# A change to a kernel

A Trainium2 kernel in Tile for eight cores. Each change is traced through the code before it is run; then its result is given, and at the end why.

## The inputs

From the reference program:

~~~python
kernel_name = 'mk_xattn_ffn_d1_seqx_r4_beda4d'
~~~

The reference program's inputs, by name, type and shape, before any split over the cores:

~~~text
x: bfloat16 [4, 512, 512]
ctx_1024: bfloat16 [4, 512, 256]
fside_BxSx2_0: bfloat16 [4, 512, 2]
L0_xattn_Wq: bfloat16 [512, 512]
L0_xattn_Wkv: bfloat16 [256, 1024]
L0_xattn_Wout: bfloat16 [512, 512]
L0_xattn_bout: bfloat16 [512]
L0_ffn_w1: bfloat16 [2048, 512]
L0_ffn_w2: bfloat16 [512, 2048]
L0_ffn_gamma: bfloat16 [512]
~~~

## The kernel

This version passes the check below.

~~~python
from contextlib import ExitStack
import ml_dtypes
import numpy as np
import concourse.bass as bass
import concourse.tile as tile
from concourse import mybir
from concourse.libnrt import PhysicalAddress, get_dma_mask_from_physical
F32 = mybir.dt.float32
F16 = mybir.dt.float16
BF = mybir.dt.bfloat16
ALU = mybir.AluOpType
ACT = mybir.ActivationFunctionType
AX = mybir.AxisListType
ENG = mybir.EngineType
MAGIC = 12582912.0
LIMIT = 240.0 * 240.0
GROUPS = [list(range(8))]
def input_shard_spec():
    b = ("core_a", "core_b")
    e = ("core_a", "core_b", "hbm")
    return {
        "x": (b, "hbm", None),
        "ctx_1024": (b, None, None),
        "fside_BxSx2_0": (b, None, None),
        "L0_ffn_w1": (e, None),
        "L0_ffn_w2": (None, e),
    }
def _consts():
    row = np.arange(128)
    bf = ml_dtypes.bfloat16
    f32c = np.zeros((128, 32), np.float32)
    f32c[:, 0:8] = np.tile(10000.0 ** (-np.arange(4) / 4.0) / (2 * np.pi), 2)[None, :]
    f32c[:, 8:12] = (row // 16 % 4)[:, None] == np.arange(4)[None, :]
    f32c[:, 12:20] = (row // 16)[:, None] == np.arange(8)[None, :]
    f32c[:, 20] = 1e-11
    f32c[:, 21] = np.log(1e-5 / 127.0)
    sel = np.zeros((16, 2, 128), np.float32)
    d = row % 16
    sel[8 + d // 2, 0, row] = 1.0
    sel[d // 2, 1, row] = np.where(d % 2 == 0, -1.0, 1.0)
    both = np.concatenate([f32c, np.eye(128).astype(bf).view(np.float32)], axis=1)
    return both, sel.reshape(16, 256).astype(bf)
def kernel(tc, ins, outs):
    nc = tc.nc
    x, ctx, pos = ins["x"], ins["ctx_1024"], ins["fside_BxSx2_0"]
    Wq, Wkv, Wout = ins["L0_xattn_Wq"], ins["L0_xattn_Wkv"], ins["L0_xattn_Wout"]
    bout, w1, w2, gamma = ins["L0_xattn_bout"], ins["L0_ffn_w1"], ins["L0_ffn_w2"], ins["L0_ffn_gamma"]
    out = outs[0]
    f32c, selc = _consts()
    seld = nc.inline_tensor(selc, name="selc")
    f32d = nc.inline_tensor(f32c, name="f32c")
    V, P, S, T = nc.vector, nc.gpsimd, nc.scalar, nc.tensor
    with (
        tc.tile_pool(name="sb", bufs=1) as sb,
        tc.tile_pool(name="wk", bufs=2) as wk,
        tc.psum_pool(name="psq", bufs=2) as psq,
        tc.psum_pool(name="psu", bufs=1) as psu,
        tc.psum_pool(name="psm", bufs=1) as psm,
        ExitStack() as order_,
    ):
        every = {ENG.Activation, ENG.Pool, ENG.SP, ENG.DVE, ENG.PE}
        order_.enter_context(tc.manual_schedule(engines=every))
        def sbt(shape, dt, name):
            return sb.tile(shape, dt, name=name)
        once = {}
        def sb1(shape, dt, name):
            if name not in once:
                once[name] = sbt(shape, dt, name)
            return once[name]
        M = psm.tile([128, 512], F32, name="M")
        MK = [psm.tile([128, 512], F32, name=f"MK{i}") for i in range(2)]
        Ub = psu.tile([128, 512], F32, name="Ub")
        def mh(i, dt, n):
            return M[:, 256 * i : 256 * i + 256].bitcast(dt)[:, 0:n]
        ident16 = sbt([128, 128], F16, "ident16")
        both = sbt([128, 96], F32, "both")
        cst, ident = both[:, 0:32], both[:, 32:96].bitcast(BF)
        sel = sbt([16, 256], BF, "sel")
        pos6 = sbt([128, 6, 2], BF, "pos6")
        xt = sbt([128, 2, 512], BF, "xt")
        ct = sbt([128, 4, 256], BF, "ct")
        wq = [sbt([128, 4, 256], BF, f"wq{i}") for i in range(2)]
        wk_ = [sbt([128, 2, 256], BF, f"wk_{i}") for i in range(2)]
        wv = sbt([128, 2, 512], BF, "wv")
        wo = sbt([128, 4, 512], BF, "wo")
        w1s = sbt([128, 2, 512], BF, "w1s")
        w2s = sbt([128, 4, 256], BF, "w2s")
        gam = sbt([128, 512], BF, "gam")
        bob = sbt([128, 512], BF, "bob")
        xb = sbt([128, 2, 512], BF, "xb")
        wkvv = Wkv.rearrange("(c p) f -> p c f", p=128)
        wqv = Wq.rearrange("(c p) f -> p c f", p=128)
        S.dma_start(out=pos6[:, 0:4, :], in_=pos[0].rearrange("(p t) c -> p t c", t=4))
        pid = S.partition_id()
        S.dma_start(out=pos6[:, 4:6, :], in_=pos[0, bass.ds((pid % 2) * 256, 256), :].rearrange("(p t) c -> p t c", t=2))
        D = nc.sync.dma_start
        D(out=xt[:], in_=x[0].rearrange("(p t) f -> p t f", t=2))
        D(out=both[:], in_=f32d[:, :])
        D(out=ct[:], in_=ctx[0].rearrange("(p t) f -> p t f", t=4))
        D(out=sel[:], in_=seld[:, :])
        D(out=wk_[0][:], in_=wkvv[:, :, 0:256])
        D(out=wq[0][:], in_=wqv[:, :, 0:256])
        D(out=wv[:], in_=wkvv[:, :, 512:1024])
        D(out=wk_[1][:], in_=wkvv[:, :, 256:512])
        D(out=wq[1][:], in_=wqv[:, :, 256:512])
        D(out=w1s[:], in_=w1.rearrange("(c p) f -> p c f", p=128))
        D(out=w2s[:], in_=w2.rearrange("(c p) f -> p c f", p=128))
        D(out=wo[:], in_=Wout.rearrange("(c p) f -> p c f", p=128))
        D(out=bob[:], in_=bout[:].partition_broadcast(128))
        D(out=gam[:], in_=gamma[:].partition_broadcast(128))
        one = sbt([128, 1], F32, "one")
        blk = sbt([128, 8], BF, "blk")
        junk = sbt([128, 512], BF, "junk")
        vaug = sbt([128, 4, 32, 18], BF, "vaug")
        onesf = sbt([128, 128], F32, "onesf")
        maskb = sbt([128, 8, 128], BF, "maskb")
        warm = sbt([128, 512], BF, "warm")
        V.memset(warm[:], 0.0)
        V.memset(one[:], 0.0)
        V.memset(vaug[:, :, :, 16], 1.0)
        V.memset(onesf[:], 1.0)
        S.activation(junk[:, 0:1], one[:], ACT.Sin)
        for _ in range(7):
            T.matmul(Ub[:], lhsT=warm[:, 0:128], rhs=warm[:], start=True, stop=True)
        st = sbt([128, 2, 6], F32, "st")
        mv = sbt([128, 2, 2], F32, "mv")
        I32 = mybir.dt.int32
        def rsqrt_steps(y, hv, var, eps, half=0.5):
            tmp = sb1([128, 2], F32, "rsqrt")[:, 0 : y.free_size()]
            yield V.tensor_scalar(hv, var, eps, half, ALU.add, ALU.mult)
            yield V.tensor_scalar(y.bitcast(I32), hv.bitcast(I32), -0.5, float(0x5F3759DF - 2**22), ALU.mult, ALU.add)
            for _ in range(2):
                yield V.tensor_tensor(tmp, y, y, ALU.mult)
                yield V.tensor_tensor(tmp, tmp, hv, ALU.mult)
                yield V.scalar_tensor_tensor(y, tmp, 1.5, y, ALU.subtract, ALU.mult)
        def rsqrt(*a):
            for _ in rsqrt_steps(*a):
                pass
        hv = sbt([128, 2], F32, "hv")
        ys = sbt([128, 2], F32, "ys")
        xc = sbt([128, 2, 512], BF, "xc")
        turns = sbt([128, 6, 2, 8], F32, "turns")
        rnd = sbt([128, 6, 2, 8], F32, "rnd")
        tab = sbt([128, 6, 16], BF, "tab")
        def angles(lo, hi):
            n = hi - lo
            P.tensor_tensor(turns[:, lo:hi, 0, :].rearrange("p t (c j) -> p t c j", c=2), pos6[:, lo:hi, :].unsqueeze(3).to_broadcast([128, n, 2, 4]),
                            cst[:, 0:8].rearrange("p (c j) -> p c j", c=2).unsqueeze(1).to_broadcast([128, n, 2, 4]), ALU.mult)
            P.tensor_scalar(turns[:, lo:hi, 1, :], turns[:, lo:hi, 0, :], 0.25, None, ALU.add)
            tf, rf = (a[:, lo:hi].rearrange("p t s d -> p (t s d)") for a in (turns, rnd))
            P.tensor_scalar(rf, tf, MAGIC, MAGIC, ALU.add, ALU.subtract)
            P.tensor_tensor(rf, tf, rf, ALU.subtract)
        def sine(lo, hi):
            S.activation(tab[:, lo:hi].rearrange("p t d -> p (t d)"), rnd[:, lo:hi].rearrange("p t s d -> p (t s d)"), ACT.Sin, scale=2 * np.pi)
        def center(t):
            V.tensor_scalar(xc[:, t, :], xt[:, t, :], mv[:, t, 0:1], None, ALU.subtract)
        for t in range(2):
            V.bn_stats(st[:, t, :], xt[:, t, :])
        for t in range(2):
            V.bn_aggr(mv[:, t, :], st[:, t, :])
        angles(0, 4)
        angles(4, 6)
        rstd = rsqrt_steps(ys[:], hv[:], mv[:, :, 1], 1e-5)
        wks = [sbt([128, 2, 128], BF, "wks0")]
        wqs = [sbt([128, 4, 128], BF, "wqs0")]
        def swap(dst, src, g0, g1):
            a, b = 128 * (g0 % 2), 128 * (g0 % 2) + 128 * (g1 - g0)
            for i in range(2):
                P.tensor_copy(dst[g0 // 2][:, :, a + i : b : 2], src[g0 // 2][:, :, a + 1 - i : b : 2])
        kTa = sbt([128, 4, 512], BF, "kTa")
        qTa = sbt([128, 4, 256], BF, "qTa")
        qma = sbt([128, 32, 256], BF, "qma")
        kT = [kTa[:, g, :] for g in range(4)]
        qT = [qTa[:, g, :] for g in range(4)]
        qm = [qma[:, 8 * g : 8 * g + 8, :] for g in range(4)]
        def mul(nm, g, p, tb, s, n):
            hold[nm, g, s] = wk.tile([128, n], BF, name=f"m{nm}{s}")
            V.tensor_tensor(hold[nm, g, s][:], p, tb[:, s, :], ALU.mult)
        def kp(g, s, c0=0, c1=2):
            w = (wk_, wks)[s][g // 2]
            for c in range(c0, c1):
                T.matmul(MK[s][:], lhsT=w[:, c, 128 * (g % 2) : 128 * (g % 2) + 128], rhs=cT[:, c, :], start=c == 0, stop=c == 1)
        def km(g, s):
            mul("k", g, MK[s][:], tabk, s, 512)
        def ka(g):
            V.tensor_tensor(kT[g], hold["k", g, 0][:], hold["k", g, 1][:], ALU.add)
        def qp(g, s):
            w = (wq, wqs)[s][g // 2]
            for c in range(4):
                T.matmul(M[:, 256 * s : 256 * s + 256], lhsT=w[:, c, 128 * (g % 2) : 128 * (g % 2) + 128], rhs=xT[:, c, :], start=c == 0, stop=c == 3)
        def qm_(g, s):
            mul("q", g, M[:, 256 * s : 256 * s + 256], tabq, s, 256)
        def qa(g):
            V.tensor_tensor(qT[g], hold["q", g, 0][:], hold["q", g, 1][:], ALU.add)
        def mask(g, t, h0=0, h1=8, E=V):
            E.tensor_tensor(qm[g][:, h0:h1, 128 * t : 128 * t + 128],
                            qT[g][:, 128 * t : 128 * t + 128].unsqueeze(1).to_broadcast([128, h1 - h0, 128]), maskb[:, h0:h1, :], ALU.mult)
        hold, vps = {}, {}
        pairs = [i ^ 1 for i in range(32)]
        def kpc(g, c):
            T.matmul(MK[0][:], lhsT=wk_[g // 2][:, c, 128 * (g % 2) : 128 * (g % 2) + 128], rhs=cT[:, c, :], start=c == 0, stop=c == 1)
        def qpc(g, c0, c1):
            for c in range(c0, c1):
                T.matmul(M[:, 0:256], lhsT=wq[g // 2][:, c, 128 * (g % 2) : 128 * (g % 2) + 128], rhs=xT[:, c, :], start=c == 0, stop=c == 3)
        def kmul(g, s):
            mul("k", g, MK[0][:], tabk, s, 512)
        def qmul(g, s):
            mul("q", g, M[:, 0:256], tabq, s, 256)
        def shuf(nm, g, n):
            hold[nm, g, 2] = wk.tile([128, n], BF, name=f"m{nm}2")
            V.stream_shuffle(hold[nm, g, 2][:].bitcast(I32), hold[nm, g, 1][:].bitcast(I32), pairs)
        def sub(nm, g, dst):
            V.tensor_tensor(dst[g], hold[nm, g, 0][:], hold[nm, g, 2][:], ALU.subtract)
        def vp(t, a):
            for c in range(2):
                T.matmul(a, lhsT=cT[:, c, 128 * t : 128 * t + 128], rhs=wv[:, c, :], start=c == 0, stop=c == 1)
            vps[t] = a
        def vev(t, E):
            E(vaug[:, t, :, 0:16], vps[t].rearrange("p (h d) -> p h d", d=16))
        Lt, Pt, U = {}, {}, {}
        order = [(0, 0), (1, 0), (0, 1), (1, 1), (0, 2), (0, 3), (1, 2), (1, 3)]
        steps = [(t, g, kt) for t, g in order for kt in range(4)]
        def qk(s):
            t, g, kt = steps[s]
            L = psq.tile([128, 2, 512], F32, name="L")
            for i in range(2):
                T.matmul(L[:, i, :], lhsT=kT[g][:, 128 * kt : 128 * kt + 128],
                         rhs=qm[g][:, 4 * i : 4 * i + 4, 128 * t : 128 * t + 128], start=True, stop=True)
            Lt[s] = L
        def ex(s):
            p = wk.tile([128, 8, 128], BF, name="Pt", bufs=3)
            S.activation(p[:].rearrange("p h q -> p (h q)"), Lt[s][:].rearrange("p a b -> p (a b)"), ACT.Exp, scale=0.25)
            Pt[s] = p
        def av(s):
            t, g, kt = steps[s]
            if kt == 0:
                U[t, g] = (MK[1], Ub)[s // 4 % 2][:, 0:136].rearrange("p (h d) -> p h d", d=17)
            for h in range(8):
                T.matmul(U[t, g][:, h, :], lhsT=Pt[s][:, h, :], rhs=vaug[:, kt, 8 * g + h, 0:17],
                         start=(kt == 0 and h == 0), stop=kt == 3, skip_group_check=True)
        an = sbt([128, 2, 512], BF, "an")
        aT = sbt([128, 4, 256], BF, "aT")
        def norm(t, g):
            u = U[t, g]
            rc = wk.tile([128, 8], F32, name="rc")
            V.reciprocal(rc[:], u[:, :, 16])
            V.tensor_tensor(an[:, t, 128 * g : 128 * g + 128].rearrange("p (h d) -> p h d", d=16), u[:, :, 0:16],
                            rc[:].unsqueeze(2).to_broadcast([128, 8, 16]), ALU.mult)
        def atr(t, g0, g1):
            bank = {(0, 2): MK[1], (0, 3): Ub, (1, 3): Ub}.get((t, g0))
            if bank is not None and g1 == g0 + 1:
                pt = bank[:, 136:200].bitcast(BF).rearrange("p (g q) -> p g q", g=1)
            else:
                pt = mh(1, BF, 128 * (g1 - g0)).rearrange("p (g q) -> p g q", q=128)
            for g in range(g0, g1):
                T.transpose(pt[:, g - g0, :], an[:, t, 128 * g : 128 * g + 128], ident[:])
            hold["a", t, g0] = pt
        def aev(t, g0, g1):
            V.tensor_copy(aT[:, g0:g1, 128 * t : 128 * t + 128], hold["a", t, g0])
        sqk = sbt([128, 4, 512], BF, "sqk")
        sqq = sbt([128, 4, 256], BF, "sqq")
        flag = sbt([1, 1], mybir.dt.int32, "flag")
        def sq(g):
            P.tensor_tensor(sqk[:, g, :], kT[g], kT[g], ALU.mult)
            P.tensor_tensor(sqq[:, g, :], qT[g], qT[g], ALU.mult)
        mx = sbt([128, 2], BF, "mx")
        mx2 = sbt([1, 2], F32, "mx2")
        def bound(i):
            if type(i) is tuple:
                for g in i:
                    for t in range(6):
                        src = sqk[:, g, 128 * t : 128 * t + 128] if t < 4 else sqq[:, g, 128 * (t - 4) : 128 * (t - 3)]
                        o = 272 + 32 * t + 8 * g
                        T.matmul(MK[1][:, o : o + 8], lhsT=src, rhs=blk[:], start=True, stop=True)
            elif i == 1:
                V.tensor_reduce(mx[:, 0:1], MK[1][:, 272:400], AX.X, ALU.max)
                V.tensor_reduce(mx[:, 1:2], MK[1][:, 400:464], AX.X, ALU.max)
            elif i == 2:
                pt = mh(1, BF, 256)
                for j in range(2):
                    T.transpose(pt[0:1, 128 * j : 128 * j + 128], mx[:, j : j + 1], ident[:])
            else:
                V.tensor_reduce(mx2[:], mh(1, BF, 256)[0:1, :].rearrange("p (j q) -> p j q", j=2), AX.X, ALU.max)
                V.tensor_scalar(flag[:], mx2[:, 0:1], mx2[:, 1:2], LIMIT, ALU.mult, ALU.is_le)
        def with_max():
            fq = wk.tile([128, 256], BF, name="fq")
            fk = wk.tile([128, 512], BF, name="fk")
            fv = wk.tile([128, 4, 16], BF, name="fv")
            with tc.For_i(0, 32, 1) as h:
                V.tensor_copy(fq[:], qma[:, bass.ds(h, 1), :].rearrange("p o q -> p (o q)"))
                V.tensor_copy(fk[:], kTa[:, bass.ds(h // 8, 1), :].rearrange("p o k -> p (o k)"))
                V.tensor_copy(fv[:], vaug[:, :, bass.ds(h, 1), 0:16].rearrange("p k o d -> p k (o d)"))
                for t in range(2):
                    l = MK[0]
                    T.matmul(l[:], lhsT=fq[:, 128 * t : 128 * t + 128], rhs=fk[:], start=True, stop=True)
                    nm = wk.tile([128, 1], F32, name="fnm")
                    sm = wk.tile([128, 1], F32, name="fsm")
                    rs = wk.tile([128, 1], F32, name="frs")
                    V.tensor_reduce(nm[:], l[:], AX.X, ALU.max)
                    V.tensor_scalar(nm[:], nm[:], -0.25, None, ALU.mult)
                    p = wk.tile([128, 512], BF, name="fp")
                    pT = wk.tile([128, 512], BF, name="fpT")
                    S.activation(p[:], l[:], ACT.Exp, bias=nm[:], scale=0.25, accum_out=sm[:])
                    pt = MK[1][:].bitcast(BF)[:, 0:512]
                    for k in range(4):
                        T.transpose(pt[:, 128 * k : 128 * k + 128], p[:, 128 * k : 128 * k + 128], ident[:])
                    V.tensor_copy(pT[:], pt)
                    u = M[:, 0:16]
                    for k in range(4):
                        T.matmul(u, lhsT=pT[:, 128 * k : 128 * k + 128], rhs=fv[:, k, :], start=k == 0, stop=k == 3)
                    V.reciprocal(rs[:], sm[:])
                    V.tensor_scalar(an[:, t, bass.ds(h * 16, 16)], u, rs[:], None, ALU.mult)
        W = {}
        ab = sbt([128, 2], F32, "ab")
        I16 = mybir.dt.int16
        wab = sbt([128, 2, 1024], BF, "wab")
        ones2 = sbt([128, 1], BF, "ones2")
        def wabs(i):
            w = (w1s if i == 0 else w2s)[:].rearrange("p a b -> p (a b)")
            V.tensor_scalar(wab[:, i, :].bitcast(I16), w.bitcast(I16), 0x7FFF, None, ALU.bitwise_and)
        def wsum(i):
            for j in range(8):
                T.matmul(M[:, 480 + i : 481 + i], lhsT=wab[:, i, 128 * j : 128 * j + 128], rhs=ones2[:], start=j == 0, stop=j == 7)
        def wkeep():
            V.tensor_copy(ab[:], M[:, 480:482])
        def wgather():
            aball = sbt([128, 8, 2], F32, "aball")
            with tc.collective(replica_groups=GROUPS, shared_outs=[aball[:]], sems=1) as cc:
                (recv,) = cc.sems
                inc = cc.remote_dma_broadcast_einops(aball[:], ab[:], remote_sem=recv, repeat="R p f -> S p R f")
                cc.wait_inc(recv, inc, acquire=[aball[:]])
            W["aball"] = aball
        mean = sbt([128, 2], F32, "mean")
        mean127 = sbt([128, 2], F32, "mean127")
        sc = sbt([128, 2], F32, "sc")
        lim = sbt([128, 2, 2], F32, "lim")
        part = sbt([128, 2], F32, "part")
        def wpart():
            V.tensor_reduce(part[:], W["aball"][:].rearrange("p r f -> p f r"), AX.X, ALU.add)
        def wtot():
            T.matmul(MK[1][:, 480:482], lhsT=onesf[:], rhs=part[:], start=True, stop=True)
        def wscale():
            V.tensor_scalar(mean[:], MK[1][:, 480:482], 1.0 / (2048 * 512), 1e-5, ALU.mult, ALU.max)
            V.reciprocal(sc[:], mean[:])
            for j, f in enumerate((1.25, -1.25)):
                V.tensor_scalar(lim[:, j, :], mean[:], f, None, ALU.mult)
            V.tensor_scalar(mean127[:], mean[:], 1.0 / 127.0, None, ALU.mult)
        def wclip(i):
            w = (w1s if i == 0 else w2s)[:].rearrange("p a b -> p (a b)")
            W["c", i] = wk.tile([128, 1024], BF, name="wc")
            V.tensor_scalar(W["c", i][:], w, lim[:, 0, i : i + 1], lim[:, 1, i : i + 1], ALU.min, ALU.max)
        def wround(i):
            W["r", i] = wk.tile([128, 1024], F16, name="wr")
            V.tensor_scalar(W["r", i][:], W["c", i][:], sc[:, i : i + 1], 1536.0, ALU.mult, ALU.add)
            W["t", i] = sbt([128, 1024], BF, f"wt{i}")
        def wtr(i, h):
            pt = M[:, 0:256].bitcast(F16)
            r = W["r", i]
            for j in range(4):
                if i == 0:
                    c, o = 2 * h + j // 2, j % 2
                    src = r[:, 512 * o + 128 * c : 512 * o + 128 * c + 128]
                else:
                    src = r[:, 256 * j + 128 * h : 256 * j + 128 * h + 128]
                T.transpose(pt[:, 128 * j : 128 * j + 128], src, ident16[:])
        def wev(i, h):
            pt = M[:, 0:256].bitcast(F16)
            V.tensor_scalar(W["t", i][:, 512 * h : 512 * h + 512], pt, 1536.0, None, ALU.subtract)
        def wsend(i):
            ev = sbt([128, 8, 1024], BF, f"wt{i}all")
            with tc.collective(replica_groups=GROUPS, shared_outs=[ev[:]], sems=1) as cc:
                (recv,) = cc.sems
                inc = cc.remote_dma_broadcast_einops(ev[:], W["t", i][:], remote_sem=recv, repeat="R p f -> S p R f")
                cc.wait_inc(recv, inc, acquire=[ev[:]])
            W["all", i] = ev
        y2 = [sbt([128, 512], BF, f"y2{t}") for t in range(2)]
        F = {}
        def wouta(t):
            a = MK[t][:]
            T.matmul(a[:], lhsT=ident[:], rhs=xb[:, t, :], start=True, stop=False)
            F["y1p", t] = a
        def woutb(t, g):
            T.matmul(F["y1p", t][:], lhsT=aT[:, g, 128 * t : 128 * t + 128], rhs=wo[:, g, :], start=False, stop=g == 3 or (t, g) == (1, 1), skip_group_check=t == 1 and g >= 2)
        def ln2a(t):
            a = F["y1p", t]
            F["y1", t] = sb1([128, 512], F32, f"y1_{t}")
            s6 = sb1([128, 6], F32, f"s6{t}")
            m2 = sb1([128, 2], F32, f"m2v{t}")
            lv = sb1([128, 1], F32, f"lv{t}")
            sinv = sb1([128, 1], F32, f"sinv{t}")
            V.bn_stats(s6[:], a[:])
            V.bn_aggr(m2[:], s6[:])
            F["ln", t] = m2, lv, sinv
        def ln2s(t):
            m2, lv, sinv = F["ln", t]
            S.activation(lv[:], m2[:, 1:2], ACT.Ln, bias=cst[:, 20:21], scale=1.0 + 1e-6)
            S.activation(sinv[:], lv[:], ACT.Exp, scale=-0.5)
            if t == 0:
                return
            es = sb1([128, 1], F32, f"es{t}")
            S.activation(es[:], lv[:], ACT.Exp, scale=0.5, bias=cst[:, 21:22])
            F["es", t] = es
        def ln2g(t):
            a, m2 = F["y1p", t], F["ln", t][0]
            gz = sb1([128, 512], F32, f"gz{t}")
            am = sb1([128, 1], F32, f"am{t}")
            V.scalar_tensor_tensor(gz[:], a[:], m2[:, 0:1], gam[:], ALU.subtract, ALU.mult)
            V.tensor_reduce(am[:], gz[:], AX.X, ALU.max, apply_absolute_value=True)
            F["gz", t] = gz, am
        def ln2r(t):
            (gz, am), sinv = F["gz", t], F["ln", t][2]
            A = sb1([128, 1], F32, f"A{t}")
            rA = sb1([128, 1], F32, f"rA{t}")
            dq = sb1([128, 1], F32, f"dq{t}")
            V.tensor_scalar(A[:], am[:], sinv[:], 1e-5, ALU.mult, ALU.max)
            V.reciprocal(rA[:], A[:])
            V.scalar_tensor_tensor(rA[:], rA[:], 127.0, sinv[:], ALU.mult, ALU.mult)
            F["A", t] = A, rA, dq
        def ln2q(t):
            gz, (A, rA, dq) = F["gz", t][0], F["A", t]
            zq = sb1([128, 512], F16, f"zq{t}")
            V.tensor_scalar(zq[:], gz[:], rA[:], 1536.0, ALU.mult, ALU.add)
            F["zq", t], F["dq", t] = zq, dq
        def ln2d(t):
            V.tensor_scalar(F["dq", t][:], F["A", t][0][:], mean127[:, 0:1], None, ALU.mult)
        def ln2f(t):
            (gz, am), sinv = F["gz", t], F["ln", t][2]
            A = sb1([128, 1], F32, f"A{t}")
            rA = sb1([128, 1], F32, f"rA{t}")
            dq = sb1([128, 1], F32, f"dq{t}")
            zq = sb1([128, 512], F16, f"zq{t}")
            V.tensor_scalar(A[:], am[:], 1.0 / 127.0, F["es", t][:], ALU.mult, ALU.max)
            V.reciprocal(rA[:], A[:])
            for h in range(2):
                V.tensor_scalar(zq[:, 256 * h : 256 * h + 256], gz[:, 256 * h : 256 * h + 256], rA[:], 1536.0, ALU.mult, ALU.add)
            V.tensor_scalar(dq[:], A[:], sinv[:], mean[:, 0:1], ALU.mult, ALU.mult)
            F["zq", t], F["dq", t] = zq, dq
        def ztr2(t):
            for h, bank in enumerate((M, Ub)):
                zp = bank[:, 256:384].bitcast(F16).rearrange("p (c q) -> p c q", c=2)
                for c in range(2):
                    T.transpose(zp[:, c, :], F["zq", t][:, 128 * (2 * h + c) : 128 * (2 * h + c) + 128], ident16[:])
                F["zp", t, h] = zp
        def y1keep(t):
            S.copy(F["y1", t][:], F["y1p", t])
        def ztr(t):
            F["zp", t] = mh(1, F16, 512).rearrange("p (c q) -> p c q", c=4)
            for c in range(4):
                T.transpose(F["zp", t][:, c, :], F["zq", t][:, 128 * c : 128 * c + 128], ident16[:])
        def zev(t):
            zT = sb1([128, 4, 128], BF, f"zT{t}")
            if t == 0:
                V.tensor_scalar(zT[:], F["zp", t], 1536.0, None, ALU.subtract)
            else:
                for h in range(2):
                    V.tensor_scalar(zT[:, 2 * h : 2 * h + 2, :], F["zp", t, h], 1536.0, None, ALU.subtract)
            F["zT", t] = zT
            F["hh", t] = sb1([128, 2048], BF, f"hh{t}")
            F["hm", t] = sb1([128, 4], F32, f"hm{t}")
            F["hq", t] = sb1([128, 2048], F16, f"hq{t}")
            F["hT", t] = sb1([128, 16, 128], BF, f"hT{t}")
        def ffn1(t, b, c0=0, c1=4):
            w1v = W["all", 0][:].rearrange("p r (c o) -> p r c o", c=4)
            if b % 2 == 0 and ("hp", t, b // 2) not in F:
                F["hp", t, b // 2] = psq.tile([128, 2, 512], F32, name="hp", tag="L")
            for c in range(c0, c1):
                T.matmul(F["hp", t, b // 2][:, b % 2, :], lhsT=F["zT", t][:, c, :], rhs=w1v[:, 2 * b : 2 * b + 2, c, :], start=c == 0, stop=c == 3)
        def hpiece(t, b):
            return F["hh", t][:, 512 * b : 512 * b + 512]
        def gelu(t, b):
            S.activation(hpiece(t, b), F["hp", t, b // 2][:, b % 2, :], ACT.Gelu, scale=F["dq", t][:])
        def hred(t, i):
            V.tensor_reduce(F["hm", t][:, i : i + 1], hpiece(t, i), AX.X, ALU.max, apply_absolute_value=True)
        def hscale(t):
            hm = F["hm", t]
            A2 = sbt([128, 1], F32, f"A2{t}")
            rA2 = sbt([128, 1], F32, f"rA2{t}")
            dq2 = sbt([128, 1], F32, f"dq2{t}")
            V.tensor_reduce(A2[:], hm[:], AX.X, ALU.max)
            V.tensor_scalar(A2[:], A2[:], 1.0 / 127.0, 1e-5 / 127.0, ALU.mult, ALU.max)
            V.reciprocal(rA2[:], A2[:])
            for b in (2, 3, 0, 1):
                V.tensor_scalar(F["hq", t][:, 512 * b : 512 * b + 512], hpiece(t, b), rA2[:], 1536.0, ALU.mult, ALU.add)
            V.tensor_scalar(dq2[:], A2[:], mean[:, 1:2], None, ALU.mult)
            F["dq2", t] = dq2
        def htr(t, j):
            pt = F["pth", t, j] = MK[j][:].bitcast(F16).rearrange("p (c q) -> p c q", q=128)
            for c in range(8):
                o = 128 * (8 * j + c)
                T.transpose(pt[:, c, :], F["hq", t][:, o : o + 128], ident16[:])
        def hev(t, j, c0=0, c1=8):
            src, dst = F["pth", t, j][:, c0:c1, :], F["hT", t][:, 8 * j + c0 : 8 * j + c1, :]
            if j == 0:
                S.activation(dst, src, ACT.Copy, bias=-1536.0)
            else:
                V.tensor_scalar(dst, src, 1536.0, None, ALU.subtract)
        def ffn2(acc, t, c0, c1, lo=0, hi=512):
            w2v = W["all", 1][:].rearrange("p r (c o) -> p r c o", c=2)
            for i in range(c0, c1):
                c = (i + 8) % 16
                T.matmul(acc, lhsT=F["hT", t][:, c, :], rhs=w2v[:, c // 2, c % 2, lo:hi], start=i == 0, stop=i == 15)
        def yout(acc, t, lo=0, hi=512):
            V.scalar_tensor_tensor(y2[t][:, lo:hi], acc, F["dq2", t][:], F["y1", t][:, lo:hi], ALU.mult, ALU.add)
        pieces = [(0, 0, 256), (0, 256, 512), (1, 0, 256), (1, 256, 512)]
        gall = [sbt([128, 8, hi - lo], BF, f"gall{i}") for i, (t, lo, hi) in enumerate(pieces)]
        def to_rank0(arm):
            base = arm.logical - arm.logical % 8
            pas = [p for p in map(PhysicalAddress.from_phys, range(arm.pa.phys // 8 * 8, arm.pa.phys // 8 * 8 + 8))]
            rank = {p.to_logical() - base: p for p in pas}
            return arm.logical % 8, rank, lambda r: get_dma_mask_from_physical(rank[r].phys, rank[0].phys)
        ov = out[:].flatten_outer_dims().rearrange("(r p t) f -> p r t f", r=8, t=2)
        def send(cc, i):
            t, lo, hi = pieces[i]
            whole, slot, src = gall[i][:], lambda r: gall[i][:, r, :], y2[t][:, lo:hi]
            for arm in tc.SwitchCoreId([ENG.Pool, ENG.SP], n=128):
                me, rank, mask = to_rank0(arm)
                if me == 0:
                    cc.wait_entry_barrier(synchronizes=[whole])
                    cc.wait_inc(cc.sems[i], sum(mask(r).bit_count() for r in range(1, 8)), acquire=[whole])
                    D(out=ov[:, 0, t, lo:hi], in_=y2[t][:, lo:hi])
                    D(out=ov[:, 1:8, t, lo:hi], in_=gall[i][:, 1:8])
                else:
                    cc.remote_dma(slot(me), src, remote_sem=cc.sems[i], pid=rank[0].pnc, routing_id=rank[0].rid, dma_engine_mask=mask(me))
        vc = V.tensor_copy
        cT = sbt([128, 2, 512], BF, "cT")
        xT = sbt([128, 4, 256], BF, "xT")
        tabT = sbt([16, 6, 128], BF, "tabT")
        tabk = sbt([128, 2, 512], BF, "tabk")
        tabq = sbt([128, 2, 256], BF, "tabq")
        tabr = sbt([128, 2, 16], BF, "tabr")
        ptk = psq.tile([128, 2, 512], F32, name="ptab", tag="L")
        pc = psq.tile([128, 2, 512], F32, name="ptc", tag="L")
        px = [a.bitcast(BF)[:, 0:512].rearrange("p (c q) -> p c q", c=4) for a in (Ub[:], pc[:, 0, :])]
        pcb = [a[:].bitcast(BF)[:, 0:512] for a in (M, MK[1])]
        ptt = ptk[:, 0, :].bitcast(BF)[0:16, 0:512].rearrange("p (t k) -> p t k", t=4)
        pttq = pc[:, 0, :].bitcast(BF)[0:16, 0:256].rearrange("p (t k) -> p t k", t=2)
        ptq = pc[:, 0, :].rearrange("p (s q) -> p s q", s=2)
        swap(wks, wk_, 0, 1)
        swap(wqs, wq, 0, 1)
        P.tensor_copy(maskb[:], cst[:, 12:20].unsqueeze(2).to_broadcast([128, 8, 128]))
        P.tensor_copy(blk[:], cst[:, 12:20])
        P.tensor_copy(ident16[:], ident[:])
        P.memset(ones2[:], 1.0)
        for t in range(2):
            P.tensor_tensor(xb[:, t, :], xt[:, t, :], bob[:], ALU.add)
        sine(0, 4)
        def ctr(c):
            for t in range(4):
                T.transpose(pcb[c][:, 128 * t : 128 * t + 128], ct[:, t, 128 * c : 128 * c + 128], ident[:])
        def xtr(t):
            for c in range(4):
                T.transpose(px[t][:, c, :], xc[:, t, 128 * c : 128 * c + 128], ident[:])
        for t in range(2):
            center(t)
        ctr(0)
        ctr(1)
        xtr(0)
        for t in range(4):
            T.transpose(ptt[:, t, :], tab[:, t, :], ident[:])
        xtr(1)
        S.copy(cT[:, 0, :], pcb[0])
        for _ in range(3):
            next(rstd)
        vc(cT[:, 1, :], pcb[1])
        next(rstd)
        vc(tabT[:, 0:4, :], ptt)
        kp(0, 0, 0, 1)
        for s in range(2):
            T.matmul(ptk[:, s, :], lhsT=sel[:, 128 * s : 128 * s + 128], rhs=tabT[:, 0:4, :], start=True, stop=True)
        S.copy(xT[:, :, 0:128], px[0])
        sine(4, 6)
        kp(0, 0, 1, 2)
        vp(0, Ub[:])
        kp(0, 1)
        next(rstd)
        vc(xT[:, :, 128:256], px[1])
        for s in range(2):
            S.copy(tabk[:, s, :], ptk[:, s, :])
        vev(0, S.copy)
        for _ in rstd:
            pass
        for t in range(2):
            V.tensor_scalar(tabr[:, t, :], tab[:, 4 + t, :], ys[:, t : t + 1], None, ALU.mult)
        km(0, 0)
        for t in range(2):
            T.transpose(pttq[:, t, :], tabr[:, t, :], ident[:])
        qp(0, 0)
        vc(tabT[:, 4:6, :], pttq)
        for s in range(2):
            T.matmul(ptq[:, s, :], lhsT=sel[:, 128 * s : 128 * s + 128], rhs=tabT[:, 4:6, :], start=True, stop=True)
        qp(0, 1)
        S.copy(tabq[:], ptq)
        S.preload_act_table_set("natural_log_exp_and_others")
        km(0, 1)
        ka(0)
        va = psq.tile([128, 2, 512], F32, name="va", tag="L")
        vp(1, va[:, 0, :])
        vp(2, MK[0][:])
        vp(3, Ub[:])
        vev(1, S.copy)
        mq = [wk.tile([128, 256], BF, name=f"mq{s}") for s in range(2)]
        for t in range(2):
            o = slice(128 * t, 128 * t + 128)
            for s in range(2):
                V.tensor_tensor(mq[s][:, o], M[:, 256 * s + 128 * t : 256 * s + 128 * t + 128], tabq[:, s, o], ALU.mult)
            V.tensor_tensor(qT[0][:, o], mq[0][:, o], mq[1][:, o], ALU.add)
            if t == 0:
                mask(0, 0, 0, 4)
                mask(0, 0, 4, 8)
                for k in range(2, 4):
                    vev(k, vc)
        qk(0)
        qk(1)
        mask(0, 1)
        L = lambda f, *a: (lambda: f(*a))
        def rope(nm, g):
            f, n, dst = (kmul, 512, kT) if nm == "k" else (qmul, 256, qT)
            f(g, 1)
            f(g, 0)
            shuf(nm, g, n)
            sub(nm, g, dst)
        tasks = {}
        def task(name, eng, dur, fn, deps=(), at=0, bank=None, opens=None, closes=False):
            tasks[name] = (eng, dur, fn, list(deps), at, bank, opens, closes)
        def rope_tasks(g, at):
            for c in range(2):
                task(f"kp{g}{c}", "PE", 0.27, L(kpc, g, c), [f"kp{g}{c - 1}"] if c else [f"km{g - 1}"] if g > 1 else [], at + c, "MK0", "MK0", c == 1)
            task(f"km{g}", "V", 1.2, lambda: (kmul(g, 1), kmul(g, 0)), [f"kp{g}1"], at, "MK0")
            task(f"kr{g}", "V", 0.8, lambda: (shuf("k", g, 512), sub("k", g, kT)), [f"km{g}"], at)
            for c in range(2):
                task(f"qp{g}{c}", "PE", 0.27, L(qpc, g, 2 * c, 2 * c + 2), [f"qp{g}{c - 1}"] if c else [f"qm{g - 1}"] if g > 1 else [], at + c, "M", "M", c == 1)
            task(f"qm{g}", "V", 0.68, lambda: (qmul(g, 1), qmul(g, 0)), [f"qp{g}1"], at, "M")
            task(f"qr{g}", "V", 0.53, lambda: (shuf("q", g, 256), sub("q", g, qT)), [f"qm{g}"], at)
            task(f"mask{g}0", "V", 0.6, L(mask, g, 0), [f"qr{g}"], at)
            task(f"mask{g}1", "P", 2.07, L(mask, g, 1, 0, 8, P), [f"qr{g}"], at)
        def norm_task(i):
            task(f"n{i}", "V", 0.45, L(norm, *order[i]), [f"av{4 * i + 3}"], 0, ("MK1", "Ub")[i % 2])
        for i in range(8):
            norm_task(i)
        rope_tasks(1, 0)
        task("wabs", "V", 0.68, lambda: (wabs(0), wabs(1)), [], 1)
        for i in range(2):
            task(f"wsum{i}", "PE", 0.18, L(wsum, i), ["wabs"], 1, "M")
        task("wkeep", "V", 0.08, wkeep, ["wsum0", "wsum1"], 0, "M")
        task("gather", "P", 0.3, wgather, ["wkeep"])
        rope_tasks(2, 1)
        task("oa0", "PE", 0.27, L(wouta, 0), ["km3"], 12, "MK0", "MK0")
        task("at00", "PE", 0.14, L(atr, 0, 0, 2), ["n0", "n2", "wkeep"], 12, "M")
        task("ae00", "V", 0.2, L(aev, 0, 0, 2), ["at00"], 0, "M")
        for g in range(2):
            task(f"ob0{g}", "PE", 0.27, L(woutb, 0, g), ["oa0", "ae00"], 13, "MK0")
        task("arrive", "X", 5.5, lambda: None, ["gather"])
        task("part", "V", 0.1, wpart, ["arrive"], 9, None)
        task("tot", "PE", 0.13, wtot, ["part", "n2"], 9, "MK1")
        task("scale", "V", 0.55, wscale, ["tot"], 9, "MK1")
        for i in range(2):
            task(f"clip{i}", "V", 0.46, L(wclip, i), ["scale"])
            task(f"round{i}", "V", 0.4, L(wround, i), [f"clip{i}"])
        rope_tasks(3, 4)
        task("sq0", "P", 1.73, L(sq, 0), ["mask11"], 5)
        for g in range(1, 4):
            task(f"sq{g}", "P", 1.73, L(sq, g), [f"qr{g}", f"kr{g}"], 8)
        task("b01", "PE", 0.3, L(bound, (0, 1)), ["av19", "sq0", "sq1"], 15, "MK1")
        task("b23", "PE", 0.3, L(bound, (2, 3)), ["b01", "sq2", "sq3"], 15, "MK1")
        prev = "qm3"
        for i in range(2):
            for h in range(2):
                task(f"wt{i}{h}", "PE", 0.27, L(wtr, i, h), [f"round{i}", prev], 14, "M")
                task(f"we{i}{h}", "V", 0.33, L(wev, i, h), [f"wt{i}{h}"], 0, "M")
                prev = f"we{i}{h}"
            task(f"send{i}", "P", 0.3, L(wsend, i), [prev])
        task("at10", "PE", 0.14, L(atr, 1, 0, 2), ["n1", "n3", "ae00"], 17, "M")
        task("ae10", "V", 0.2, L(aev, 1, 0, 2), ["at10"], 0, "M")
        task("at02", "PE", 0.08, L(atr, 0, 2, 3), ["n4"], 17, "MK1")
        task("ae02", "V", 0.13, L(aev, 0, 2, 3), ["at02"], 0, "MK1")
        task("ob02", "PE", 0.27, L(woutb, 0, 2), ["oa0", "ae02"], 18, "MK0")
        task("at03", "PE", 0.08, L(atr, 0, 3, 4), ["n5", "ae02"], 20, "Ub")
        task("ae03", "V", 0.13, L(aev, 0, 3, 4), ["at03"], 0, "Ub")
        task("ob03", "PE", 0.27, L(woutb, 0, 3), ["ob00", "ob01", "ob02", "ae03"], 20, "MK0", None, True)
        task("l2a", "V", 0.8, L(ln2a, 0), ["ob03"], 0, "MK0")
        task("l2s", "S", 0.43, L(ln2s, 0), ["l2a"])
        task("l2g", "V", 1.35, L(ln2g, 0), ["l2a"], 0, "MK0")
        task("l2r", "V", 0.6, L(ln2r, 0), ["l2g", "l2s"])
        task("l2q", "V", 0.4, L(ln2q, 0), ["l2r"])
        task("zt", "PE", 0.27, L(ztr, 0), ["l2q", "ae12"], 24, "M")
        task("bmax", "V", 0.33, L(bound, 1), ["b23", "ae02"], 0, "MK1")
        task("btr", "PE", 0.14, L(bound, 2), ["bmax", "ae10"], 0, "M")
        task("bflag", "V", 0.6, L(bound, 3), ["btr"], 0, "M")
        task("oa1", "PE", 0.27, L(wouta, 1), ["n6"], 27, "MK1", "MK1")
        task("ob10", "PE", 0.27, L(woutb, 1, 0), ["oa1", "ae10"], 28, "MK1")
        task("at12", "PE", 0.08, L(atr, 1, 2, 3), ["n6", "ae03", "bflag"], 27, "M")
        task("ae12", "V", 0.13, L(aev, 1, 2, 3), ["at12"], 0, "M")
        task("ob11", "PE", 0.27, L(woutb, 1, 1), ["ob10"], 28, "MK1")
        def run():
            clock = {"PE": 20.96, "V": 22.61, "P": 21.86, "S": 20.6, "X": 0.0}
            done = {"qk0": 20.4, "qk1": 20.96}
            by = {f"qk{s}": "PE" for s in range(2)}
            last = {"M": {"V": 21.62}, "MK0": {"V": 20.62}, "Ub": {"V": 21.22}}
            opened = {}
            left = list(tasks)
            core = [x for s in range(32) for x in ((("qk", s + 2),) if s + 2 < 32 else ()) + (("av", s),)]
            core.reverse()
            lat = 0.2
            def start(eng, deps, bank):
                t = max([clock[eng]] + [done[d] + (0.12 if by[d] == eng != "PE" else 0.0 if by[d] == eng else lat) for d in deps])
                for e, end in last.get(bank, {}).items():
                    if e != eng:
                        t = max(t, end + lat)
                return t
            def put(name, eng, t, dur, bank):
                clock[eng] = done[name] = t + dur
                by[name] = eng
                if bank:
                    last.setdefault(bank, {})[eng] = t + dur
            nex = 0
            spent = 0.0
            while core or left or nex < 32:
                step = core[-1][1] - 2 * (core[-1][0] == "qk") if core else 32
                best = None
                for i, n in enumerate(left):
                    eng, dur, fn, deps, at, bank, opens, closes = tasks[n]
                    if at > step or any(d not in done for d in deps):
                        continue
                    if eng == "PE" and bank in opened and opened[bank] != n[:3]:
                        continue
                    t = start(eng, deps, bank)
                    if eng == "PE":
                        if core:
                            kind, s = core[-1]
                            cd = core_deps(kind, s)
                            if all(d in done for d in cd):
                                r = start("PE", cd, core_bank(kind, s))
                                late = t <= clock["PE"] + 0.02 and (n in ("at03", "ob03", "btr") or step >= at + 3 and spent + dur < 0.46)
                                if not late and t + dur > r + 0.12:
                                    continue
                    key = (t, i)
                    if best is None or key < best[0]:
                        best = key, n
                c = None
                if core:
                    kind, s = core[-1]
                    cd = core_deps(kind, s)
                    if all(d in done for d in cd):
                        c = start("PE", cd, core_bank(kind, s))
                e = max(clock["S"], done[f"qk{nex}"] + 0.05) if nex < 32 and f"qk{nex}" in done else None
                if e is not None and (best is None or e < best[0][0]) and (c is None or e < c):
                    ex(nex)
                    put(f"ex{nex}", "S", e, 0.9, None)
                    nex += 1
                    continue
                if c is not None and (best is None or c < best[0][0]):
                    core.pop()
                    (qk if kind == "qk" else av)(s)
                    spent = 0.0 if kind == "qk" else spent
                    put(f"{kind}{s}", "PE", c, 0.53 if kind == "qk" else 0.19, core_bank(kind, s))
                    continue
                assert best is not None, (left, core[-1:])
                n = best[1]
                eng, dur, fn, deps, at, bank, opens, closes = tasks[n]
                left.remove(n)
                fn()
                put(n, eng, best[0][0], dur, bank)
                spent += dur if eng == "PE" else 0.0
                if opens:
                    opened[bank] = n.replace("oa", "ob")[:3]
                if closes:
                    opened.pop(bank, None)
        def core_deps(kind, s):
            t, g, kt = steps[s]
            if kind == "av":
                return [f"ex{s}"] + ([f"n{s // 4 - 2}"] if s >= 8 else []) + (["scale"] if s >= 16 else []) + (["ae02", "b23"] if s >= 24 else []) + (["ae03"] if s >= 28 else [])
            return [f"ex{s - 2}"] + ([f"kr{g}", f"mask{g}{t}"] if g else [])
        def core_bank(kind, s):
            return ("MK1", "Ub")[s // 4 % 2] if kind == "av" else None
        run()
        y1keep(0)
        safe = nc.values_load(flag[:], min_val=0, max_val=1)
        with tc.If(safe == 0, preferred_fallthrough_block=False):
            with_max()
            for t in range(2):
                atr(t, 0, 3 + (t == 0))
                aev(t, 0, 3 + (t == 0))
                wouta(t)
                for g in range(2 + 2 * (t == 0)):
                    woutb(t, g)
            ln2a(0)
            ln2s(0)
            ln2g(0)
            ln2r(0)
            ln2q(0)
            y1keep(0)
            ztr(0)
        with tc.collective(replica_groups=GROUPS, shared_outs=[g_[:] for g_ in gall], sems=4) as cc:
            zev(0)
            atr(1, 3, 4)
            aev(1, 3, 4)
            woutb(1, 2)
            woutb(1, 3)
            ffn1(0, 0)
            ln2a(1)
            ln2d(0)
            ln2s(1)
            S.activation(junk[:, 0:1], one[:], ACT.Gelu)
            for b in range(1, 3):
                ffn1(0, b)
            ffn1(0, 3, 0, 2)
            ln2g(1)
            for b in range(2):
                gelu(0, b)
            ln2f(1)
            ztr2(1)
            ffn1(0, 3, 2, 4)
            for b in range(2, 4):
                gelu(0, b)
            y1keep(1)
            zev(1)
            for b in range(4):
                hred(0, b)
            hscale(0)
            for b in range(2):
                ffn1(1, b)
            for b in range(2):
                gelu(1, b)
            ffn1(1, 2)
            ffn1(1, 3, 0, 3)
            htr(0, 1)
            ffn1(1, 3, 3, 4)
            for b in range(2, 4):
                gelu(1, b)
            hred(1, 0)
            hev(0, 1, 0, 4)
            hev(0, 1, 4, 8)
            htr(0, 0)
            hev(0, 0, 0, 4)
            hev(0, 0, 4, 8)
            for b in range(1, 4):
                hred(1, b)
            hscale(1)
            acc = [Ub[:, 0:256], M[:, 0:256], *(psq.tile([128, 512], F32, name=f"acc{i}", tag="L")[:, 0 : hi - lo] for i, (t, lo, hi) in enumerate(pieces[2:]))]
            def second(i, c0, c1):
                t, lo, hi = pieces[i]
                ffn2(acc[i], t, c0, c1, lo, hi)
            def result(i):
                yout(acc[i], *pieces[i])
                send(cc, i)
            second(0, 0, 8)
            second(1, 0, 8)
            second(0, 8, 16)
            result(0)
            htr(1, 1)
            second(1, 8, 14)
            hev(1, 1, 0, 4)
            hev(1, 1, 4, 8)
            htr(1, 0)
            hev(1, 0, 0, 4)
            hev(1, 0, 4, 8)
            second(1, 14, 16)
            result(1)
            for i in range(2, 4):
                second(i, 0, 16)
                result(i)
~~~

## The check

Each version is built for the chip and then run in the instruction-level simulator with its race detector on. The run must end, and the outputs must be finite and agree with the reference within bounds. A version can fail by a data race, a semaphore race, a deadlock, NaN or inf, wrong values, a read of memory that it has not written, or a refusal by the build. The simulator fills memory that was never written with NaN and refuses most reads of bytes that still belong to an earlier tile. Tile gives a tile its slot at its first write; tiles of one tag take their slots in the order in which the code first writes them, while other ready work may be reordered; a deadlock over slots is found when the kernel is built.

## Change 1, to the kernel above

~~~diff
--- before.py
+++ after.py
@@ -312,12 +312,11 @@
                     V.tensor_scalar(an[:, t, bass.ds(h * 16, 16)], u, rs[:], None, ALU.mult)
         W = {}
         ab = sbt([128, 2], F32, "ab")
-        I16 = mybir.dt.int16
         wab = sbt([128, 2, 1024], BF, "wab")
         ones2 = sbt([128, 1], BF, "ones2")
         def wabs(i):
             w = (w1s if i == 0 else w2s)[:].rearrange("p a b -> p (a b)")
-            V.tensor_scalar(wab[:, i, :].bitcast(I16), w.bitcast(I16), 0x7FFF, None, ALU.bitwise_and)
+            P.tensor_scalar(wab[:, i, :], w, 0.0, None, ALU.abs_max)
         def wsum(i):
             for j in range(8):
                 T.matmul(M[:, 480 + i : 481 + i], lhsT=wab[:, i, 128 * j : 128 * j + 128], rhs=ones2[:], start=j == 0, stop=j == 7)
@@ -638,7 +637,7 @@
         for i in range(8):
             norm_task(i)
         rope_tasks(1, 0)
-        task("wabs", "V", 0.68, lambda: (wabs(0), wabs(1)), [], 1)
+        task("wabs", "P", 3.0, lambda: (wabs(0), wabs(1)), [], 1)
         for i in range(2):
             task(f"wsum{i}", "PE", 0.18, L(wsum, i), ["wabs"], 1, "M")
         task("wkeep", "V", 0.08, wkeep, ["wsum0", "wsum1"], 0, "M")
~~~

### Trace

1. The hunks in order.
 - Hunk 1 drops `I16 = mybir.dt.int16`. In `wabs(i)` the V `bitwise_and` with 0x7FFF on int16 views becomes `P.tensor_scalar(wab[:, i, :], w, 0.0, None, ALU.abs_max)`, touching SBUF `wab[:, i, :]` and `w1s` or `w2s`, each viewed as [128, 1024] bf16.
 - Hunk 2 moves task `wabs` from "V", 0.68 to "P", 3.0, with no deps and at=1. No bank, pool tag or semaphore is named.

2. Is `I16` read elsewhere? Its only printed use was the replaced line. `shuf` and `rsqrt_steps` use `I32`, defined on its own line, and `ident16` is an unrelated name. No name error follows.

3. Does the value change? For w = -0.5, `abs_max` with 0.0 gives max(0.5, 0) = 0.5, as did clearing the sign bit. The result is a bf16 magnitude, so the fp32 path and the bf16 store lose nothing. -0.0 gives a zero either way. `wsum` sums the same numbers.

4. Is the operand legal on Pool? `wab` and `w` are both in SBUF, so the PSUM ban on GpSimd in the Trainium skill's PSUM page is not touched. `w` is `rearrange("p a b -> p (a b)")` of contiguous tiles: 2x512 or 4x256, 1024 elements, matching `wab[:, i, :]`. The form with scalar2 None already runs on Pool in `P.tensor_scalar(turns[...], ..., 0.25, None, ALU.add)`. Whether Pool takes `abs_max` specifically, the Trainium skill does not say; this remains a residual refusal risk.

5. Who writes the inputs first? `D(out=w1s[:]...)` and `D(out=w2s[:]...)` fill both tiles, and Tile tracks the DMA-to-Pool read. The later V reads in `wclip` only read w1s/w2s. `wab` is written by Pool and read by PE as `lhsT` in `wsum`, a tracked cross-engine edge. `ones2` is set by `P.memset` earlier. No consecutive Pool instruction reads `wab`, and the two calls write i=0 and i=1, disjoint halves, so the Q7 ordering warning has nothing to bite on.

6. Does the later finish move `wsum` into an open group in bank M? `wsum` has start at j=0, which clears bits across the bank. `qp{g}0` sets `opened["M"]` to "qp1" and so on, and `qp{g}1` closes it; the test `opened[bank] != n[:3]` skips "wsu" meanwhile. The eight matmuls of one `wsum(i)` are issued in one `fn()`. Columns 480 and 481 lie outside `qp` (0:256) and `at00` (256:384, which also waits on `wkeep`). `ztr` covers 256:512 but follows `l2q`, far behind `wkeep`. Closed.

7. Can `run()` hit its assert? By model, `wabs` starts on P at about 21.86 and ends at about 24.86. `wsum` follows, then `wkeep` and `gather`, `arrive` adds 5.5, and `scale` comes after it. `av16` requires "scale". If scale were late, `core_deps` would be unmet, the PE fit test would be skipped, and the chain tasks (at ≤ 9) could be taken. `tot` needs `n2`, from av11, before the block. PE tasks are refused for fit only when the core step is itself startable, so something is always chosen.

8. Does Pool order create a cycle? `mask11` may slip behind `wabs`, but it is first needed at qk12. The first trip, qk4 at (1,0), uses the `mask(0, 1)` already issued. Later Pool work is three masks of 2.07, four `sq` of 1.73, the gather and the two `send` tasks of 0.3; with 3.0 added, the masks and `sq` likely still end before av24, which needs `b23` and comes later at about 0.9 per step. All queues follow one traced order in which each producer precedes its consumers, so in-order engines do not cross-wait over data. All cores trace the same order, so the gather peers agree.

9. Could a shifted order put `oa1` before `bmax` on MK1? No direct dep joins them. `av24` waits for `b23`, `n6` needs av27, and `oa1` needs `n6`; `bmax` is ready shortly after `b23` and `ae02`. The exps between av24 and av27 leave V time for it, and step 8 shows no new Pool stall before that. Nothing points to inversion.

10. Slots: `wab` stays in `sb` with the same shape and `wk` tags are unchanged. `wc`, `wr` and rope tiles are still allocated behind the same dependencies. No growth.

11. The riskiest access is the Pool write of `wab` before PE's `lhsT=wab[...]`, closed by the tracked edge and `task(f"wsum{i}", ..., ["wabs"], 1, "M")`. Unproven is only `abs_max` on Pool. The forecast is a pass, with a build refusal as the main alternative.

Verdict before the run: it passes the check (chance of passing: 82 in 100).

### Result

The version was refused by the build.

~~~text
AssertionError: tensor_scalar on nc.gpsimd: op0=abs_max and op1=bypass must each be one of bypass, add, subtract, mult, max, min, is_equal, is_gt, is_ge, is_le, is_lt, the Pool engine's TENSOR_SCALAR op set (neuron-cc: NCC_IXCG966 "Instruction engine check failed (Pool)"; a bit-vector op pair is a Vector-engine-only form there, NCC_IBIR766). not_equal and the bit-vector ops run on nc.vector.tensor_scalar; divide, pow, mod and abs_max on neither engine's tensor_scalar
~~~

## Trying a fix

Step 4 left open this risk: the message refuses op0=abs_max on nc.gpsimd, the `P.tensor_scalar` in `wabs`. Pool must form the magnitude from listed operations; w - 2*min(w, 0) does so exactly, with min, mult and a tensor subtract that `angles` already runs on Pool.

~~~diff
--- before.py
+++ after.py
@@ -317,5 +317,6 @@
         def wabs(i):
             w = (w1s if i == 0 else w2s)[:].rearrange("p a b -> p (a b)")
-            P.tensor_scalar(wab[:, i, :], w, 0.0, None, ALU.abs_max)
+            P.tensor_scalar(wab[:, i, :], w, 0.0, 2.0, ALU.min, ALU.mult)
+            P.tensor_tensor(wab[:, i, :], w, wab[:, i, :], ALU.subtract)
         def wsum(i):
             for j in range(8):
~~~

Both operations stand in the printed Pool set, and the subtract overwrites its second input as `angles` does. Doubling a bf16 value is exact, so the result is w or -w without rounding. Each partition stays on one Q7 core between the two instructions, and no tile is added. The remaining risk is the task order with `wabs` on Pool, which the refusal hid; its modelled duration of 3.0 is kept. Chance of passing: 88 in 100.

The patched version passed the check.

The run confirms that `min`, `mult` and the tensor `subtract` build on Pool and that the outputs stay within bounds, with the traced order holding under the kept 3.0; the patched version was not run on a chip. The patch cures the fault for the check. It gives up the single Pool instruction per half of `wab` for two, and the estimate of 3.0 for four instructions is untested.

## Why change 1 failed

Each ALU op of a Pool `tensor_scalar` has to belong to Pool's op set for that instruction; the message names no operand shape, memory or timing. The rule comes from the message alone. It also excludes the same op on `V`, so changing only the engine would not have helped. Before the change, `wabs` was protected by a bit-vector op on `V`, where the message places such ops.

On a chip. The build refuses this version, so no program exists and nothing reaches a chip.

The trace in hindsight. Step 4 went wrong in its weighing. It raised the deciding question, whether Pool takes `abs_max`, and then let the pass stand. Its support was `P.tensor_scalar(turns[...], ..., 0.25, None, ALU.add)`, which shows that the operand form is accepted on Pool with `add`; it says nothing of another ALU op.

The printed kernel held a warning. Its other Pool `tensor_scalar` calls use only `ALU.add` and `ALU.subtract`, and `abs_max` occurs nowhere in it. Absolute values were taken by a bit mask on `V` or by `apply_absolute_value=True` in `tensor_reduce`. That does not prove a refusal, but it made the new op the riskiest item, and 82 too high.

Step 3 holds as arithmetic, but no such instruction exists on that engine. Steps 6 to 9 were not tested by the refused build. The patched version keeps `wabs` on Pool at 3.0 and passed, which bears out the outcome those steps forecast, though not their clock figures. Step 11 named the refusal as the main alternative.

To carry over. When a change gives a Pool `tensor_scalar` an ALU op that the kernel does not already use in a Pool `tensor_scalar`, check that op against Pool's own list for that instruction, even if the kernel uses it on another engine or in another instruction; another op passing in the same form proves nothing about it.
